# Start-up order of the attention stage: split load of the first input rows, and earlier statistics and normalisation of batch 0

A Trainium2 kernel in raw Bass, reviewed for correctness before it was run.

## The reference

~~~python
import numpy as np
import jax
import jax.numpy as jnp
def _softmax(x, axis=-1):
    return jax.nn.softmax(x, axis=axis)
def _gelu(x):
    return jax.nn.gelu(x, approximate=True)
def _silu(x):
    return jax.nn.silu(x)
def _sigmoid(x):
    return jax.nn.sigmoid(x)
def _layernorm(x, axis=-1, eps=1e-05):
    m = jnp.mean(x, axis=axis, keepdims=True)
    v = jnp.var(x, axis=axis, keepdims=True)
    return (x - m) / jnp.sqrt(v + eps)
def _scatter_add(tgt, idx, src, axis=0):
    return tgt.at[idx].add(src)
def _segment_sum(src, seg, n):
    return jax.ops.segment_sum(src, seg, n)
kernel_name = 'mk_xattn_ffn_d2_seqx_r4_18616d'
def setup_inputs(seed: int=0):
    np.random.seed(seed)
    _w = jnp.asarray
    def _rec_inputs():
        import jax
        import jax.numpy as jnp
        _rk = jax.random.key(seed)
        x = 7.22e-05 + 1 * jax.random.normal(jax.random.fold_in(_rk, 1), (32, 100, 256), jnp.float32)
        _lenS = 100 - jax.random.randint(jax.random.fold_in(_rk, 7), (32,), 0, max(1, 100 // 4) + 1, jnp.int32)
        _lenS2 = 361 - jax.random.randint(jax.random.fold_in(_rk, 8), (32,), 0, max(1, 361 // 4) + 1, jnp.int32)
        _ctx_1024P = jax.random.normal(jax.random.fold_in(_rk, 11), (32, 16, 256), jnp.float32)
        _ctx_1024c = jax.random.dirichlet(jax.random.fold_in(_rk, 511), 0.3 * jnp.ones((16,), jnp.float32), (32, 361))
        _ctx_1024t = jnp.einsum('bsk,bkd->bsd', _ctx_1024c, _ctx_1024P)
        _ctx_1024t = _ctx_1024t * jax.lax.rsqrt(jnp.mean(jnp.square(_ctx_1024t)) + 1e-12) * 0.953939
        ctx_1024 = 4.13588e-05 + 0.999923 * (_ctx_1024t + 0.3 * jax.random.normal(jax.random.fold_in(_rk, 611), (32, 361, 256), jnp.float32))
        return (x, ctx_1024)
    x, ctx_1024 = _rec_inputs()
    def _L0_xattn_setup():
        import jax, jax.numpy as jnp
        import numpy as np
        B, LQ, LK, D = (4, 512, 512, 256)
        H = 16
        HD = D // H
        key = jax.random.key(seed)
        ks = jax.random.split(key, 4)
        std = 0.02
        return {'x': jax.random.normal(ks[0], (B, LQ, D), dtype=jnp.float32), 'text_input': jax.random.normal(ks[1], (B, LK, D), dtype=jnp.float32), 'Wq': jax.random.normal(ks[2], (D, D), dtype=jnp.float32) * std, 'bq': jnp.zeros((D,), dtype=jnp.float32), 'Wkv': jax.random.normal(ks[3], (D, 2 * D), dtype=jnp.float32) * std, 'bkv': jnp.zeros((2 * D,), dtype=jnp.float32)}
    _L0_xattn_all = _L0_xattn_setup()
    _L0_xattn_in = {k: v for k, v in _L0_xattn_all.items() if k in ('Wq', 'bq', 'Wkv', 'bkv')}
    del _L0_xattn_all
    def _L0_ffn_setup():
        import jax, jax.numpy as jnp
        import numpy as np
        E, D, F = (8, 256, 1024)
        LN_EPS = 1e-05
        key = jax.random.key(seed)
        k = jax.random.split(key, 8)
        x = jax.random.normal(k[0], (4, 512, D), jnp.float32)
        centroids = jax.random.normal(k[1], (E, D), jnp.float32) * 0.1
        ln_g = jnp.ones((E, D), jnp.float32)
        ln_b = jnp.zeros((E, D), jnp.float32)
        w1 = jax.random.normal(k[2], (E, F, D), jnp.float32) * (1.0 / np.sqrt(D))
        b1 = jnp.zeros((E, F), jnp.float32)
        w2 = jax.random.normal(k[3], (E, D, F), jnp.float32) * (1.0 / np.sqrt(F))
        b2 = jnp.zeros((E, D), jnp.float32)
        return {'input_features': x, 'centroids': centroids, 'ln_g': ln_g, 'ln_b': ln_b, 'w1': w1, 'b1': b1, 'w2': w2, 'b2': b2}
    _L0_ffn_all = _L0_ffn_setup()
    _L0_ffn_in = {k: v for k, v in _L0_ffn_all.items() if k in ('centroids', 'ln_g', 'ln_b', 'w1', 'b1', 'w2', 'b2')}
    del _L0_ffn_all
    def _L1_xattn_setup():
        import jax, jax.numpy as jnp
        import numpy as np
        DIM_Q = 256
        DIM_V = 256
        NUM_HEADS = 8
        LN_EPS = 1e-05
        def _layernorm(x, gamma, beta):
            mu = jnp.mean(x, axis=-1, keepdims=True)
            var = jnp.mean((x - mu) ** 2, axis=-1, keepdims=True)
            return (x - mu) * jax.lax.rsqrt(var + LN_EPS) * gamma + beta
        key = jax.random.key(seed)
        ks = jax.random.split(key, 12)
        B, NQ, NK = (4, 256, 1024)
        s_in = 1.0 / np.sqrt(DIM_Q)
        s_v = 1.0 / np.sqrt(DIM_V)
        return {'Q': jax.random.normal(ks[0], (B, NQ, DIM_Q), dtype=jnp.float32), 'K': jax.random.normal(ks[1], (B, NK, DIM_Q), dtype=jnp.float32), 'Wq': jax.random.uniform(ks[2], (DIM_V, DIM_Q), jnp.float32, -s_in, s_in), 'bq': jax.random.uniform(ks[3], (DIM_V,), jnp.float32, -s_in, s_in), 'Wk': jax.random.uniform(ks[4], (DIM_V, DIM_Q), jnp.float32, -s_in, s_in), 'bk': jax.random.uniform(ks[5], (DIM_V,), jnp.float32, -s_in, s_in), 'Wv': jax.random.uniform(ks[6], (DIM_V, DIM_Q), jnp.float32, -s_in, s_in), 'bv': jax.random.uniform(ks[7], (DIM_V,), jnp.float32, -s_in, s_in), 'Wo': jax.random.uniform(ks[8], (DIM_V, DIM_V), jnp.float32, -s_v, s_v), 'bo': jax.random.uniform(ks[9], (DIM_V,), jnp.float32, -s_v, s_v), 'g0': jnp.ones((DIM_V,), jnp.float32), 'b0': jnp.zeros((DIM_V,), jnp.float32), 'g1': jnp.ones((DIM_V,), jnp.float32), 'b1': jnp.zeros((DIM_V,), jnp.float32)}
    _L1_xattn_all = _L1_xattn_setup()
    _L1_xattn_in = {k: v for k, v in _L1_xattn_all.items() if k in ('Wq', 'bq', 'Wk', 'bk', 'Wv', 'bv', 'Wo', 'bo', 'g0', 'b0', 'g1', 'b1')}
    del _L1_xattn_all
    def _L1_ffn_setup():
        import jax, jax.numpy as jnp
        import numpy as np
        TOP_K = 2
        EPS = 1e-09
        key = jax.random.key(seed)
        ks = jax.random.split(key, 6)
        B, T, D, H, E = (4, 512, 256, 512, 8)
        x = jax.random.normal(ks[0], (B, T, D), dtype=jnp.float32)
        Wg = jax.random.normal(ks[1], (E, D), dtype=jnp.float32) * 0.02
        W1 = jax.random.normal(ks[2], (E, 2 * H, D), dtype=jnp.float32) * 0.02
        b1 = jax.random.normal(ks[3], (E, 2 * H), dtype=jnp.float32) * 0.02
        Wo = jax.random.normal(ks[4], (D, H), dtype=jnp.float32) * 0.02
        bo = jax.random.normal(ks[5], (D,), dtype=jnp.float32) * 0.02
        return {'x': x, 'Wg': Wg, 'W1': W1, 'b1': b1, 'Wo': Wo, 'bo': bo}
    _L1_ffn_all = _L1_ffn_setup()
    _L1_ffn_in = {k: v for k, v in _L1_ffn_all.items() if k in ('Wg', 'W1', 'b1', 'Wo', 'bo')}
    del _L1_ffn_all
    return {'x': x, 'ctx_1024': ctx_1024, 'L0_xattn_Wq': _L0_xattn_in['Wq'], 'L0_xattn_bq': _L0_xattn_in['bq'], 'L0_xattn_Wkv': _L0_xattn_in['Wkv'], 'L0_xattn_bkv': _L0_xattn_in['bkv'], 'L0_ffn_centroids': _L0_ffn_in['centroids'], 'L0_ffn_ln_g': _L0_ffn_in['ln_g'], 'L0_ffn_ln_b': _L0_ffn_in['ln_b'], 'L0_ffn_w1': _L0_ffn_in['w1'], 'L0_ffn_b1': _L0_ffn_in['b1'], 'L0_ffn_w2': _L0_ffn_in['w2'], 'L0_ffn_b2': _L0_ffn_in['b2'], 'L1_xattn_Wq': _L1_xattn_in['Wq'], 'L1_xattn_bq': _L1_xattn_in['bq'], 'L1_xattn_Wk': _L1_xattn_in['Wk'], 'L1_xattn_bk': _L1_xattn_in['bk'], 'L1_xattn_Wv': _L1_xattn_in['Wv'], 'L1_xattn_bv': _L1_xattn_in['bv'], 'L1_xattn_Wo': _L1_xattn_in['Wo'], 'L1_xattn_bo': _L1_xattn_in['bo'], 'L1_xattn_g0': _L1_xattn_in['g0'], 'L1_xattn_b0': _L1_xattn_in['b0'], 'L1_xattn_g1': _L1_xattn_in['g1'], 'L1_xattn_b1': _L1_xattn_in['b1'], 'L1_ffn_Wg': _L1_ffn_in['Wg'], 'L1_ffn_W1': _L1_ffn_in['W1'], 'L1_ffn_b1': _L1_ffn_in['b1'], 'L1_ffn_Wo': _L1_ffn_in['Wo'], 'L1_ffn_bo': _L1_ffn_in['bo']}
def reference(x, ctx_1024, L0_xattn_Wq, L0_xattn_bq, L0_xattn_Wkv, L0_xattn_bkv, L0_ffn_centroids, L0_ffn_ln_g, L0_ffn_ln_b, L0_ffn_w1, L0_ffn_b1, L0_ffn_w2, L0_ffn_b2, L1_xattn_Wq, L1_xattn_bq, L1_xattn_Wk, L1_xattn_bk, L1_xattn_Wv, L1_xattn_bv, L1_xattn_Wo, L1_xattn_bo, L1_xattn_g0, L1_xattn_b0, L1_xattn_g1, L1_xattn_b1, L1_ffn_Wg, L1_ffn_W1, L1_ffn_b1, L1_ffn_Wo, L1_ffn_bo):
    import jax
    import jax.numpy as jnp
    def _L0_xattn_ref(x, text_input, Wq, bq, Wkv, bkv):
        import jax, jax.numpy as jnp
        import numpy as np
        B, LQ, LK, D = (4, 512, 512, 256)
        H = 16
        HD = D // H
        b, lq, d = x.shape
        lk = text_input.shape[1]
        Q = x @ Wq + bq
        KV = text_input @ Wkv + bkv
        K, V = jnp.split(KV, 2, axis=-1)
        Q = Q.reshape(b, lq, H, HD)
        K = K.reshape(b, lk, H, HD)
        V = V.reshape(b, lk, H, HD)
        scale = 1.0 / jnp.sqrt(jnp.asarray(HD, dtype=Q.dtype))
        scores = jnp.einsum('bqhd,bkhd->bhqk', Q, K) * scale
        attn = jax.nn.softmax(scores, axis=-1)
        out = jnp.einsum('bhqk,bkhd->bqhd', attn, V)
        return out.reshape(b, lq, d)
    def _L0_ffn_ref(input_features, centroids, ln_g, ln_b, w1, b1, w2, b2):
        import jax, jax.numpy as jnp
        import numpy as np
        E, D, F = (8, 256, 1024)
        LN_EPS = 1e-05
        x = input_features.reshape(-1, D)
        aff = jax.lax.stop_gradient(x) @ centroids.T
        assign = jnp.argmax(aff, axis=1)
        onehot = jax.nn.one_hot(assign, E, dtype=x.dtype)
        mu = jnp.mean(x, axis=-1, keepdims=True)
        var = jnp.mean((x - mu) ** 2, axis=-1, keepdims=True)
        xhat = (x - mu) * jax.lax.rsqrt(var + LN_EPS)
        xn = xhat[None, :, :] * ln_g[:, None, :] + ln_b[:, None, :]
        h = jax.nn.relu(jnp.einsum('etd,efd->etf', xn, w1) + b1[:, None, :])
        y = x[None, :, :] + jnp.einsum('etf,edf->etd', h, w2) + b2[:, None, :]
        alpha = jax.nn.sigmoid(x @ centroids.T)
        a = alpha.T[:, :, None]
        gated = a * y + (1.0 - a) * x[None, :, :]
        out = jnp.einsum('te,etd->td', onehot, gated)
        return out.reshape(input_features.shape)
    def _L1_xattn_ref(Q, K, Wq, bq, Wk, bk, Wv, bv, Wo, bo, g0, b0, g1, b1):
        import jax, jax.numpy as jnp
        import numpy as np
        DIM_Q = 256
        DIM_V = 256
        NUM_HEADS = 8
        LN_EPS = 1e-05
        def _layernorm(x, gamma, beta):
            mu = jnp.mean(x, axis=-1, keepdims=True)
            var = jnp.mean((x - mu) ** 2, axis=-1, keepdims=True)
            return (x - mu) * jax.lax.rsqrt(var + LN_EPS) * gamma + beta
        B, NQ, _ = Q.shape
        NK = K.shape[1]
        H = NUM_HEADS
        dh = DIM_V // H
        q = Q @ Wq.T + bq
        k = K @ Wk.T + bk
        v = K @ Wv.T + bv
        qh = q.reshape(B, NQ, H, dh)
        kh = k.reshape(B, NK, H, dh)
        vh = v.reshape(B, NK, H, dh)
        scores = jnp.einsum('bqhd,bkhd->bhqk', qh, kh) / np.sqrt(DIM_V).astype(np.float32)
        A = jax.nn.softmax(scores, axis=-1)
        oh = qh + jnp.einsum('bhqk,bkhd->bqhd', A, vh)
        O = oh.reshape(B, NQ, DIM_V)
        O = _layernorm(O, g0, b0)
        O = O + jax.nn.relu(O @ Wo.T + bo)
        O = _layernorm(O, g1, b1)
        return O
    def _L1_ffn_ref(x, Wg, W1, b1, Wo, bo):
        import jax, jax.numpy as jnp
        import numpy as np
        TOP_K = 2
        EPS = 1e-09
        E = Wg.shape[0]
        gate_logits = jnp.einsum('btd,ed->bte', x, Wg)
        gate_scores = jax.nn.softmax(gate_logits, axis=-1)
        topk_val, topk_idx = jax.lax.top_k(gate_scores, TOP_K)
        topk_val = topk_val / (topk_val.sum(axis=-1, keepdims=True) + EPS)
        comb = (jax.nn.one_hot(topk_idx, E, dtype=x.dtype) * topk_val[..., None]).sum(axis=-2)
        out = jnp.zeros_like(x)
        for e in range(E):
            h = jnp.einsum('btd,hd->bth', x, W1[e]) + b1[e]
            a, b = jnp.split(h, 2, axis=-1)
            g = a * jax.nn.sigmoid(b)
            eo = jnp.einsum('bth,dh->btd', g, Wo) + bo
            out = out + eo * comb[..., e:e + 1]
        return out
    x = x + _L0_xattn_ref(_layernorm(x, axis=-1), ctx_1024, L0_xattn_Wq, L0_xattn_bq, L0_xattn_Wkv, L0_xattn_bkv)
    x = x + _L0_ffn_ref(_layernorm(x, axis=-1), L0_ffn_centroids, L0_ffn_ln_g, L0_ffn_ln_b, L0_ffn_w1, L0_ffn_b1, L0_ffn_w2, L0_ffn_b2)
    x = x + _L1_xattn_ref(_layernorm(x, axis=-1), ctx_1024, L1_xattn_Wq, L1_xattn_bq, L1_xattn_Wk, L1_xattn_bk, L1_xattn_Wv, L1_xattn_bv, L1_xattn_Wo, L1_xattn_bo, L1_xattn_g0, L1_xattn_b0, L1_xattn_g1, L1_xattn_b1)
    x = x + _L1_ffn_ref(_layernorm(x, axis=-1), L1_ffn_Wg, L1_ffn_W1, L1_ffn_b1, L1_ffn_Wo, L1_ffn_bo)
    return x
_drawn_inputs = setup_inputs
def setup_inputs(seed=0):
    import zlib
    import numpy as np
    out = dict(_drawn_inputs(seed))
    spreads = {'L0_xattn_bq': (0.0, 0.509),
     'L0_xattn_bkv': (0.0, 0.1),
     'L0_ffn_ln_g': (1.0, 0.2),
     'L0_ffn_ln_b': (0.0, 0.276),
     'L0_ffn_b1': (0.0, 0.274),
     'L0_ffn_b2': (0.0, 0.1),
     'L1_xattn_g0': (1.0, 0.2),
     'L1_xattn_b0': (0.0, 0.1),
     'L1_xattn_g1': (1.0, 0.2),
     'L1_xattn_b1': (0.0, 0.1)}
    factors = {'L0_xattn_Wq': 2.819,
     'L1_xattn_Wk': 6.525,
     'L1_xattn_bk': 64.0,
     'L1_xattn_bo': 5.473,
     'L1_ffn_Wg': 2.957,
     'L1_ffn_b1': 37.882,
     'L1_ffn_bo': 6.379}
    for name, (base, spread) in spreads.items():
        noise = np.random.default_rng([zlib.crc32(name.encode()), seed]).standard_normal(out[name].shape)
        drawn = base * np.exp(spread * noise) if base else spread * noise
        out[name] = jnp.asarray(drawn.astype(out[name].dtype))
    for name, factor in factors.items():
        out[name] = (out[name] * factor).astype(out[name].dtype)
    return out
~~~

## The kernel before

This version passed the check below.

Parts that the change does not touch are left out, as marked.

~~~python
from contextlib import ExitStack
import concourse.bass as bass
from concourse import mybir
ALU = mybir.AluOpType
ACT = mybir.ActivationFunctionType
F32 = mybir.dt.float32
BF16 = mybir.dt.bfloat16
F32R = mybir.dt.float32r
I32 = mybir.dt.int32
AX_X = mybir.AxisListType.X
NB, LQ, LK, D = 32, 100, 361, 256
DC = D // 128
LKP = LK + LK % 2
KTILES = [(0, 121), (121, 120), (241, 120)]
E = 8
F = 1024
FC = F // 128
GH = F // 2
TOK = NB * LQ
FLAT = TOK // 128
LN_EPS = 1e-5
def slot_tiles(pairs):
# ... lines 23 to 25 left out
NTMAX = 64
EARLY, LISTED = 4, 1
KEPT = {"before": [LQ, LQ], "ones": [128, 128], "run": [128, E, NB], "pref": [LQ, E], "tile_no": [128, NTMAX],
        "tok_no": [LQ, 1], "ident": [128, 128]}
class Batch:
# ... lines 31 to 37 left out
    def plus(self, k):
        q = self.p + k
        return Batch(self.r + q // 2, q % 2, self.low + k)
def fixed(b):
    return Batch(b // 2, b % 2, b)
LOOP_FROM, LOOP_TO = 4, NB - 4
ROWS = 32
GROUPS = 128 // ROWS
def run_steps(engine, step):
    def peeled(t):
        step(fixed(t + 2).plus(-2), 0 <= t + 1 < NB, t + 2 < NB, 0 <= t < NB, 0 <= t - 1 < NB)
    for t in range(-1, LOOP_FROM):
        peeled(t)
# ... lines 51 to 55 left out
def stage_semaphore(nc, sems, name):
    sems.append(nc.alloc_semaphore(name=name))
# ... lines 58 to 72 left out
def attention(nc, layer, t, env):
    H = 16 if layer == 0 else 8
    HD = D // H
    HT = ROWS // HD
    PER = DC * HT
    VW = 32 if layer == 0 else 64
    HG = 128 // VW
    NG = H // HG
    NP = H // 2
    NS = 3
    AHEAD = 5 + layer
    SCALE = 0.25 if layer == 0 else 1.0 / 16.0
    LAG = 2 * layer
    RC = layer * DC
    X = env["X"]
# ... lines 88 to 94 left out
    POS = {head_at(pos): pos for pos in range(H)}
    sems = []
    with ExitStack() as ctx:
        def sb(name, shape, dt=F32):
            return ctx.enter_context(nc.sbuf_tensor(tag + name, shape, dt))
        def sem(name):
            return stage_semaphore(nc, sems, tag + name)
# ... lines 102 to 121 left out
        QM = [sb(f"QM{p}", [128, DC, HT, LQ], F32R) for p in range(2)]
        QL = sb("QL", [128, DC, HT, LQ], F32R)
        KF = sb("KF", [128, DC, LKP])
        KT = [sb(f"KT{p}", [128, DC, LKP], F32R) for p in range(2)]
        KL = [sb(f"KL{p}", [128, DC, LKP], F32R) for p in range(2)]
        V = [sb(f"V{p}", [128, 3, H, VW]) for p in range(2)]
# ... lines 128 to 130 left out
        MXM = sb("MXM", [128, DC, HT, LQ], BF16) if layer == 0 else mxT[:].unsqueeze(2)
        Pr = sb("Pr", [128, 3, H * LQ])
        wk, wv = (Pr[:, k, 0:DC * D].rearrange("p (c d) -> p c d", c=DC) for k in range(2))
        avs = sb("avs", [128, NG, LQ])
        oT = avs
        rs = sb("rs", [LQ, H])
        o = sb("o", [LQ, D])
        st = sb("st", [LQ, 6])
        NL = 2 if layer == 0 else 4
        APPLIED = (0, 1) if layer == 0 else (0, 3)
        mv = [sb(f"mv{k}", [LQ, 2]) for k in range(NL)]
        ve = [sb(f"ve{k}", [LQ, 1]) for k in range(NL)]
        rstd = [sb(f"rstd{k}", [LQ, 2 if layer == 0 and k == 1 else 1]) for k in range(NL)]
        nmr = [sb(f"nmr{k}", [LQ, 1]) for k in range(NL)]
        if layer == 0:
            xp = sb("xp", [LQ, D])
            var2 = sb("var2", [LQ, 1])
            rstd2 = sb("rstd2", [LQ, 1])
        keep = sb("keep", [LQ, D])
        rows = sb("rows", [128, DC, E])
        if layer == 1:
            wo = sb("wo", [128, DC, D])
            g0b, b0b, g1b, b1b, bob = (sb(n, [LQ, D]) for n in ("g0b", "b0b", "g1b", "b1b", "bob"))
            qtok = [sb(f"qtok{p}", [LQ, D]) for p in range(2)]
            o1 = sb("o1", [LQ, D])
            o2 = sb("o2", [LQ, D])
            o3 = sb("o3", [LQ, D])
            yg = [sb(f"yg{p}", [LQ, D]) for p in range(2)]
            gidx = [sb(f"gidx{p}", [LQ, 1], I32) for p in range(2)]
        ST = ctx.enter_context(nc.psum_tensor(tag + "ST", [128, GROUPS, 512], F32))
        SM = ctx.enter_context(nc.psum_tensor(tag + "SM", [128, 2, 512], F32))
        M0 = ctx.enter_context(nc.psum_tensor(tag + "M0", [128, 512], F32))
        M1 = ctx.enter_context(nc.psum_tensor(tag + "M1", [128, 512], F32))
        wk_loaded = sem("wk_loaded")
        wv_loaded = sem("wv_loaded")
        first_low = sem("first_low")
        w_high = sem("w_high")
        w_split = sem("w_split")
        ch_ready = sem("ch_ready")
        cl_ready = sem("cl_ready")
        AFF = (RC + DC) * LQ
        loaded = sem("loaded")
        rest_loaded = sem("rest_loaded")
        xp_ready = sem("xp_ready")
        x_loaded = sem("x_loaded")
        x_rest_loaded = sem("x_rest_loaded")
        ct_loaded = [sem(f"ct_loaded{p}") for p in range(2)]
        pads_set = sem("pads_set")
        xh_ready = sem("xh_ready")
        xT_ps = sem("xT_ps")
        xT_sb = sem("xT_sb")
        q_ps = sem("q_ps")
        k_ps = sem("k_ps")
        v_ps = sem("v_ps")
        qf_ready = sem("qf_ready")
        q_hi_ready = sem("q_hi_ready")
        q_lo_ready = sem("q_lo_ready")
        ql_ready = sem("ql_ready")
        kt_ready = sem("kt_ready")
        kl_ready = sem("kl_ready")
        qm_ready = sem("qm_ready")
        k_evac = sem("k_evac")
        v_evac = sem("v_evac")
        qtok_ready = sem("qtok_ready")
        qtok_used = sem("qtok_used")
        sm_ps = sem("sm_ps")
        max_done = sem("max_done")
        mxr_ready = sem("mxr_ready")
        mxT_ps = sem("mxT_ps")
        mxT_ready = sem("mxT_ready")
        mxm_ready = sem("mxm_ready")
        st_ps = sem("st_ps")
        exp_done = sem("exp_done")
        av_ps = sem("av_ps")
        avs_copied = sem("avs_copied")
        avt_ps = sem("avt_ps")
        norm_read = sem("norm_read")
        var_ready = [sem(f"var_ready{k}") for k in range(NL)]
        rstd_ready = [sem(f"rstd_ready{k}") for k in range(NL)]
        nmr_ready = [sem(f"nmr_ready{k}") for k in range(NL)]
        var2_ready = sem("var2_ready")
        rstd2_ready = sem("rstd2_ready")
        attended_ready = sem("attended_ready")
        x_done = sem("x_done")
        qtok_biased = sem("qtok_biased")
        bias_ready = sem("bias_ready")
        keep_ready = sem("keep_ready")
        keep_stored = sem("keep_stored")
        x_stored = sem("x_stored")
        w1_loaded = sem("w1_loaded")
        dve_own = [sem(f"dve_own{k}") for k in range(3)]
        dve_turns = sem("dve_turns")
        pool_turns = env["pool_turns"]
        o1_ready = sem("o1_ready")
        o3_ready = sem("o3_ready")
        x3_ready = sem("x3_ready")
        oT_ps = sem("oT_ps")
        oT_sb = sem("oT_sb")
        wo_ps = sem("wo_ps")
        wo_used = sem("wo_used")
        yg_loaded = [sem(f"yg_loaded{p}") for p in range(2)]
        x2_done = sem("x2_done")
        gidx_ready = sem("gidx_ready")
        first = [(bq, t["bq"]), (bk, t["bk"]), (ident, t["ident"]), (wq, t["wq"])]
        if layer == 0:
            first += [(mask, t["mask"])]
        rest = [(bvb, t["bv"].partition_broadcast(LQ)), (rows, t["rows"])]
        if layer == 0:
            rest += [(env["kept"][n], t[n]) for n in KEPT]
        if layer == 1:
            rest += [(wo, t["wo"])]
            rest += [(w, t[n].partition_broadcast(LQ))
                     for w, n in ((g0b, "g0"), (b0b, "b0"), (g1b, "g1"), (b1b, "b1"), (bob, "bo"))]
        FIRST_LOADED = 16 * len(first)
        REST_LOADED = 16 * len(rest)
        block = ctx.enter_context(nc.Block())
        @block.sync
        def _(sp):
            def load(b):
                if b.low >= 2:
                    sp.wait_ge(cl_ready, b.count(1, -1))
                if b.low == 2:
                    sp.wait_ge(first_low, 1)
                sp.dma_start(ct[b.p][:], t["ctx"][bass.ds(b.at, 1)].rearrange("o p c k -> p (o c) k")
                             ).then_inc(ct_loaded[b.p], 16)
            def store(b):
                sp.wait_ge(keep_ready, b.count(1, 1))
                sp.dma_start(t["keep"][bass.ds(b.at * LQ, LQ), :], keep[:]).then_inc(keep_stored, 16)
                if layer == 1:
                    sp.wait_ge(x3_ready, b.count(1, 1))
                    sp.dma_start(t["x_rows"][bass.ds(b.at * LQ, LQ), :],
                                 X[0:LQ, bass.ds(b.at, 1), :].rearrange("q o d -> q (o d)")).then_inc(x_stored, 16)
            sp.dma_start(wk, t["wk"]).then_inc(wk_loaded, 16)
            load(fixed(0))
            sp.dma_start(wv, t["wv"]).then_inc(wv_loaded, 16)
            if layer == 0:
                sp.dma_start(X[0:LQ, 0:4], t["x"][0:4].rearrange("b q d -> q b d")).then_inc(x_loaded, 16)
            for dst, src in first:
                sp.dma_start(dst[:], src).then_inc(loaded, 16)
            load(fixed(1))
            for dst, src in rest:
                sp.dma_start(dst[:], src).then_inc(rest_loaded, 16)
            if layer == 0:
                sp.dma_start(X[0:LQ, 4:NB], t["x"][4:NB].rearrange("b q d -> q b d")).then_inc(x_rest_loaded, 16)
            for b in range(2, AHEAD):
                load(fixed(b))
            with sp.Fori(0, E) as i:
                for p in range(2):
                    load(Batch(i, p, p).plus(AHEAD))
                    store(Batch(i, p, p))
                sp.dma_start(env["w1"][:, bass.ds(i, 1)].rearrange("p o c f -> p (o c f)"),
                             t["w1"][:, bass.ds(i, 1)].rearrange("p o c f -> p (o c f)")).then_inc(w1_loaded, 16)
            with sp.Fori(E, (NB - 6) // 2) as i:
                for p in range(2):
                    load(Batch(i, p, p).plus(AHEAD))
                    store(Batch(i, p, p))
            for b in range(NB - 6, NB):
                if b + AHEAD < NB:
                    load(fixed(b + AHEAD))
                store(fixed(b))
            sp.wait_ge(keep_stored, 16 * NB)
            if layer == 1:
                sp.wait_ge(x_stored, 16 * NB)
            sp.wait_ge(w1_loaded, 16 * E)
        @block.tensor
        def _(pe):
            def summed(out, pairs):
                steps = [(c, lhs, rhs) for c in range(DC) for lhs, rhs in pairs]
                for k, (c, lhs, rhs) in enumerate(steps):
                    last = nc.tensor.matmul(out, lhs(c), rhs(c), start=(k == 0), stop=(k == len(steps) - 1))
                return last
            def project_k(b, h):
                def w(weights):
                    return lambda c: weights[:, c, h * 128:(h + 1) * 128]
                def x(context):
                    return lambda c: context[b.p][:, c, :]
                summed(M1[:, 0:LKP], [(w(wkh), x(ch)), (w(wkh), x(cl)), (w(wkl), x(ch))]).then_inc(k_ps, 1)
            def project_v(b, kt, M, c0):
                k0, n = KTILES[kt]
                def x(context):
                    return lambda c: context[b.p][:, c, k0:k0 + n]
                def w(weights):
                    return lambda c: weights[:, c, :]
# ... lines 314 to 420 left out
            def free_m0(nxt, fr):
                if fr:
                    pe.wait_ge(v_evac, nxt.count(2, 2))
                    if layer == 1:
                        pe.wait_ge(qtok_ready, nxt.count(1, 1))
            def start_k(nxt, nxt2, prev, tail):
                pe.wait_ge(v_evac, nxt.count(2, 1))
                if tail:
                    pe.wait_ge(wo_used, prev.count(1, 1))
                first_k(nxt2)
            def step(b, fr, ahead, back, tail):
                nxt, nxt2, prev = b.plus(1), b.plus(2), b.plus(-1)
                def rows_of(*pairs):
                    if fr:
# ... lines 435 to 471 left out
                if ahead:
                    start_k(nxt, nxt2, prev, tail)
                rows_of(*((7,), ())[layer])
                if back:
# ... lines 476 to 480 left out
            pe.wait_ge(first_low, 1)
            first_k(fixed(0))
            pe.wait_ge(w_split, 2)
            pe.wait_ge(loaded, FIRST_LOADED)
            pe.wait_ge(pads_set, 4)
            run_steps(pe, step)
            if layer == 1:
                for b in (NB, NB + 1):
                    pe.wait_ge(wo_used, b)
                    out_transposes(fixed(b), False, True)
                    out_product(fixed(b), False, True)
        @block.scalar
        def _(act):
# ... lines 494 to 581 left out
                    front(b.plus(1))
                if ahead:
                    high_context(b.plus(2))
                if fr:
                    copy_k(b.plus(1), 1)
                if back:
                    max_columns(b)
                if fr:
                    projected(b.plus(1))
                if back:
                    act.wait_ge(av_ps, b.count(1))
                for s in range(NS):
                    if back:
                        n = KTILES[s][1]
                        act.wait_ge(st_ps, b.count(NS, s + 1))
                        nc.scalar.activation(Pr[0:n, s, :].rearrange("p (r q) -> p r q", r=GROUPS),
                                             ST[0:n, :, 0:PER * LQ], ACT.Exp, scale=SCALE).then_inc(exp_done, 1)
                    if fr and s == 0:
                        values_out(b.plus(1))
                    if tail and layer == 0 and s == 1:
                        attended_rows(b.plus(-1))
                    if tail and s == 2:
                        prev = b.plus(-1)
                        copy_out(prev, 0, RC + DC if prev.low >= LAG else DC)
                    if tail and layer == 0 and s == 2:
                        kept(b.plus(-1))
                    if ahead and s == 2:
                        input_rows(b.plus(2))
                if back:
                    act.wait_ge(av_ps, b.count(1, 1))
                    act.wait_ge(avt_ps, b.count(1))
                    nc.scalar.activation(avs[:], M0[:, 0:NG * LQ].rearrange("p (g q) -> p g q", g=NG), ACT.Copy
                                         ).then_inc(avs_copied, 1)
                if ahead:
                    copy_k(b.plus(2), 0)
                if layer == 1 and tail and b.plus(-2).low >= 0:
                    kept(b.plus(-2))
            act.wait_ge(wk_loaded, 16)
            nc.scalar.activation(wkh[:], wk, ACT.Copy).then_inc(w_high, 1)
            high_context(fixed(0))
            act.wait_ge(wv_loaded, 16)
            nc.scalar.activation(wvh[:], wv, ACT.Copy).then_inc(w_high, 1)
            act.wait_ge(loaded, FIRST_LOADED)
            act.wait_ge(pads_set, 4)
            copy_k(fixed(0), 0)
            input_rows(fixed(0))
            run_steps(act, step)
            if layer == 1:
                copy_out(fixed(NB), DC, 2 * DC)
                kept(fixed(NB - 1))
                copy_out(fixed(NB + 1), DC, 2 * DC)
        @block.gpsimd
        def _(pool):
            def wait_apart():
                pool.sem_inc(pool_turns, 1)
            def power(k, b):
                pool.wait_ge(var_ready[k], b.count(1, 1))
                if k in APPLIED:
                    pool.wait_ge(xh_ready if k == 0 else keep_ready, b.count(1))
                n = rstd[k].shape[1]
                nc.gpsimd.tensor_tensor(rstd[k][:], ve[k][:].to_broadcast([LQ, n]), powers[:, 0:n], ALU.pow
                                        ).then_inc(rstd_ready[k], 1)
                if k in APPLIED:
                    pool.wait_ge(rstd_ready[k], b.count(1, 1))
                    wait_apart()
                    if layer == 0 and k == 1:
                        nc.gpsimd.tensor_scalar(var2[:], mv[k][:, 1:2], rstd[k][:, 1:2], LN_EPS, ALU.mult, ALU.add
                                                ).then_inc(var2_ready, 1)
                    nc.gpsimd.tensor_scalar(nmr[k][:], mv[k][:, 0:1], rstd[k][:, 0:1], -1.0, ALU.mult, ALU.mult
                                            ).then_inc(nmr_ready[k], 1)
                if layer == 0 and k == 1:
                    pool.wait_ge(var2_ready, b.count(1, 1))
                    nc.gpsimd.tensor_tensor(rstd2[:], var2[:], powers[:, 0:1], ALU.pow).then_inc(rstd2_ready, 1)
            def xrow(b):
                return X[0:LQ, bass.ds(b.at, 1), :].rearrange("q o d -> q (o d)")
            def value_bias(b):
                if b.low == 0:
                    pool.wait_ge(rest_loaded, REST_LOADED)
                pool.wait_ge(xh_ready, b.count(1, 1))
                wait_apart()
                nc.gpsimd.tensor_tensor(xrow(b), xrow(b), bvb[:], ALU.add).then_inc(bias_ready, 1)
            def attended(b):
                pool.wait_ge(norm_read, b.count(1, 1))
                pool.wait_ge(bias_ready, b.count(1, 1))
                wait_apart()
                nc.gpsimd.tensor_tensor(xrow(b), xrow(b), o[:], ALU.add).then_inc(attended_ready, 1)
            def attended_twice(b):
                pool.wait_ge(xp_ready, b.count(1, 1))
                wait_apart()
                nc.gpsimd.tensor_tensor(xrow(b), xrow(b), xp[:], ALU.add).then_inc(x_done, 1)
# ... lines 672 to 728 left out
            def step(b, fr, ahead, back, tail):
                nxt, nxt2, prev, prev2 = b.plus(1), b.plus(2), b.plus(-1), b.plus(-2)
                ends = layer == 1 and tail and prev2.low >= 0
                if back and layer == 0:
                    masked_max(b)
                if ends:
                    power(2, prev2)
                if tail and layer == 0:
                    attended(prev)
                if tail and layer == 0:
                    power(1, prev)
                if tail and layer == 1:
                    power(1, prev)
                if fr:
                    low_parts(nxt)
                if ahead and layer == 1:
                    if tail:
                        pool.wait_ge(o1_ready, prev.count(1, 1))
                    low_context(nxt2)
                if ends:
                    residual1(prev2)
                if ahead:
                    power(0, nxt2)
                if ahead and layer == 0:
                    low_context(nxt2)
                if tail and layer == 0:
                    attended_twice(prev)
                if ahead and layer == 1 and nxt2.low + 1 < NB:
                    gather_rows(nxt2.plus(1))
                if fr:
                    masked_low(nxt)
                if ends:
                    power(3, prev2)
                if fr and layer == 0:
                    value_bias(nxt)
                if fr and layer == 1:
                    query_bias(nxt)
                if ahead and layer == 1 and nxt2.low + 1 < NB:
                    gather(nxt2.plus(1))
                if back and layer == 1:
                    queries_added(b)
            if layer == 1:
                for b in range(2):
                    gather_rows(fixed(b))
                    gather(fixed(b))
            nc.gpsimd.memset(powers[:, 0:1], -0.5)
            nc.gpsimd.memset(powers[:, 1:2], -1.0)
            nc.gpsimd.memset(ones_bf[:], 1.0).then_inc(pads_set, 1)
            nc.gpsimd.memset(V[0][:], 0.0).then_inc(pads_set, 1)
            pool.wait_ge(ch_ready, 1)
            nc.gpsimd.tensor_tensor(cl[0][:, 1], ct[0][:, 1], ch[0][:, 1], ALU.subtract).then_inc(cl_ready, 1)
            nc.gpsimd.memset(V[1][:], 0.0).then_inc(pads_set, 1)
            pool.wait_ge(loaded, FIRST_LOADED)
            pool.wait_ge(pads_set, 3)
            for p in range(2):
                nc.gpsimd.memset(V[p][:, :, :, HD:HD + 1], 1.0)
            if layer == 0:
                nc.gpsimd.tensor_copy(mask_bf[:], mask[:])
            nc.gpsimd.tensor_scalar(neg_ident[:], ident[0:LQ, 0:LQ], -1.0 / HD, 0.0, ALU.mult, ALU.add
                                    ).then_inc(pads_set, 1)
            pool.wait_ge(pads_set, 4)
            power(0, fixed(0))
            run_steps(pool, step)
            if layer == 1:
                power(2, fixed(NB - 1))
                residual1(fixed(NB - 1))
                power(3, fixed(NB - 1))
        @block.vector
        def _(dve):
            V_ = nc.vector
            link = Links(dve, dve_own[0])
            def wait_apart():
                dve.sem_inc(dve_turns, 1)
            def norm_stats(k, b, src):
                moments(src)
                variance(k, b)
            def moments(src):
                wait_apart()
                link.counted(V_.bn_stats(st[:], src))
            def variance(k, b):
                link.settled()
                if k in APPLIED:
                    dve.wait_ge(nmr_ready[k], b.count(1))
                wait_apart()
                link(V_.bn_aggr(mv[k][:], st[:]))
                V_.tensor_scalar(ve[k][:], mv[k][:, 1:2], LN_EPS, None, ALU.add).then_inc(var_ready[k], 1)
            def rstd_of(k, b):
                dve.wait_ge(rstd_ready[k], b.count(1, 1))
            def xrow(b):
                return X[0:LQ, bass.ds(b.at, 1), :].rearrange("q o d -> q (o d)")
            def input_stats(b):
                if layer == 1:
                    dve.wait_ge(yg_loaded[b.p], b.r * 16 + 16)
                    V_.scalar_tensor_tensor(xrow(b), yg[b.p][:], env["alpha"][:, bass.ds(b.at, 1)], xrow(b),
                                            ALU.mult, ALU.add).then_inc(x2_done, 1)
                    dve.wait_ge(x2_done, b.count(1, 1))
                norm_stats(0, b, xrow(b))
            def masked_queries(b):
                dve.wait_ge(qf_ready, b.count(1, 1))
                if b.low >= 2:
                    dve.wait_ge(st_ps, b.count(NS, -NS))
                V_.tensor_tensor(
                    QM[b.p][:], qf[:].unsqueeze(2).to_broadcast([128, DC, HT, LQ]),
                    mask[:].unsqueeze(1).unsqueeze(3).to_broadcast([128, DC, HT, LQ]), ALU.mult).then_inc(qm_ready, 1)
            def maxima(b, j):
# ... lines 834 to 870 left out
            def tail1a(b):
                dve.wait_ge(oT_ps, b.count(1))
                dve.wait_ge(wo_used, b.count(1))
                link(scaled(o1[:], 1, o[:], g0b[:]))
            def tail1c(b):
                rstd_of(1, b)
                shifted(o1[:], 1, b0b[:]).then_inc(o1_ready, 1)
                dve.wait_ge(o1_ready, b.count(1, 1))
            def take_product(b, out, routed):
                dve.wait_ge(wo_ps, b.count(1, 1))
                if out:
                    last = V_.tensor_tensor(o2[:], M1[0:LQ, 0:D], bob[:], ALU.add)
                if routed:
                    last = V_.tensor_copy(
                        env["aff"][:, bass.ds(b.plus(-LAG).at, 1), :].rearrange("q o e -> q (o e)"),
                        M1[0:LQ, AFF:AFF + E])
                last.then_inc(wo_used, 1)
            def tail1b(b):
                dve.wait_ge(wo_used, b.count(1, 1))
                link(V_.scalar_tensor_tensor(o2[:], o2[:], 0.0, o1[:], ALU.max, ALU.add))
                norm_stats(2, b, o2[:])
                dve.wait_ge(x3_ready, b.count(1))
                link(scaled(o3[:], 2, o2[:], g1b[:]))
            def end1(b, part):
                if part == 0:
                    rstd_of(2, b)
                    shifted(o3[:], 2, b1b[:]).then_inc(o3_ready, 1)
                else:
                    dve.wait_ge(x3_ready, b.count(1, 1))
                    norm_stats(3, b, xrow(b))
            def step0(b, fr, ahead, back, tail):
                nxt, nxt2, prev = b.plus(1), b.plus(2), b.plus(-1)
                if fr:
                    masked_queries(nxt)
                for j in range(NP):
                    if tail and j == 6:
                        take_product(prev, False, True)
                    if fr:
                        maxima(nxt, j)
                    if tail and j == 0:
                        residual(prev)
                        residual_stats(prev)
                    if ahead and j == 1:
                        moments(xrow(nxt2))
                    if ahead and j == 2:
                        variance(0, nxt2)
                if fr:
                    repeat_max(nxt)
                if back:
                    normalise(b)
            def step1(b, fr, ahead, back, tail):
                nxt, nxt2, prev, prev2 = b.plus(1), b.plus(2), b.plus(-1), b.plus(-2)
                ends = tail and prev2.low >= 0
                if tail:
                    residual(prev)
                    residual_stats(prev)
                for j in range(NP):
                    if fr:
                        maxima(nxt, j)
                    if tail and j == 0:
                        tail1a(prev)
                        tail1c(prev)
                    if ends and j == 2:
                        end1(prev2, 0)
                    if ahead and j == 2:
                        input_stats(nxt2)
                    if tail and j == 2:
                        take_product(prev, True, prev.low >= 2)
                    if ends and j == 2:
                        end1(prev2, 1)
                if fr:
                    repeat_max(nxt)
                if back:
                    normalise(b)
                if tail:
                    tail1b(prev)
            step = (step0, step1)[layer]
            dve.wait_ge(w_high, 1)
            V_.tensor_tensor(wkl[:], wk, wkh[:], ALU.subtract).then_inc(w_split, 1)
            dve.wait_ge(ch_ready, 1)
            V_.tensor_tensor(cl[0][:, 0], ct[0][:, 0], ch[0][:, 0], ALU.subtract).then_inc(first_low, 1)
            dve.wait_ge(loaded, FIRST_LOADED)
            dve.wait_ge(w_high, 2)
            V_.tensor_tensor(wvl[:], wv, wvh[:], ALU.subtract).then_inc(w_split, 1)
            if layer == 0:
                dve.wait_ge(x_loaded, 16)
            input_stats(fixed(0))
            run_dve(dve, step, link, dve_own, OWN_PER_ROUND[layer])
            if layer == 1:
                end1(fixed(NB - 1), 0)
                end1(fixed(NB - 1), 1)
                take_product(fixed(NB), False, True)
                take_product(fixed(NB + 1), False, True)
    end_stage(nc, sems)
def run_dve(dve, step, link, own, per):
    def peeled(t):
        step(fixed(t + 2).plus(-2), 0 <= t + 1 < NB, t + 2 < NB, 0 <= t < NB, 0 <= t - 1 < NB)
    for t in range(-1, LOOP_FROM):
        peeled(t)
    with dve.Fori(LOOP_FROM // 2, LOOP_TO // 2) as i:
        link.sem, link.base, link.n = own[1], (i - LOOP_FROM // 2) * per, 0
        for p in range(2):
            step(Batch(i, p, LOOP_FROM + p), True, True, True, True)
        assert link.n == per, link.n
    link.sem, link.base, link.n = own[2], 0, 0
    for t in range(LOOP_TO, NB + 1):
        peeled(t)
OWN_PER_ROUND = (10, 24)
def routing(nc, layer, t, env):
    NT = (NT0, NT1)[layer]
    tag = f"r{layer}_"
    BE = NB * E
    sems = []
    with ExitStack() as ctx:
        def sb(name, shape, dt=F32):
            return ctx.enter_context(nc.sbuf_tensor(tag + name, shape, dt))
        def sem(name):
            return stage_semaphore(nc, sems, tag + name)
        before, ones, run, pref, tile_no, tok_no, ident = (env["kept"][n] for n in KEPT)
        top = sb("top", [LQ, NB])
        w = sb("w", [LQ, NB, E])
        pr = sb("pr", [LQ, NB, E])
        M = [sb(f"M{k}", [LQ, NB, E]) for k in range(2)]
        MM = sb("MM", [LQ, NB, E])
        pos = sb("pos", [LQ, NB, E])
        tot = sb("tot", [128, E, NB])
        upto = sb("upto", [128, E, NB])
        cmp2 = sb("cmp2", [128, NTMAX, E])
        count = sb("count", [128, E], I32)
        ntile = sb("ntile", [128, E], I32)
# ... lines 1001 to 1029 left out
        PS = ctx.enter_context(nc.psum_tensor(tag + "PS", [128, 4, 512], F32))
# ... lines 1031 to 1046 left out
        AFF = env["aff"]
# ... lines 1048 to 1095 left out
        def _(dve):
            V_ = nc.vector
# ... lines 1098 to 1151 left out
            for k in range(layer + 1):
# ... lines 1153 to 1164 left out
                for half in range(2):
                    H = NB // 2
# ... lines 1167 to 1194 left out
def expert_tiles(nc, t, env):
    NT = NT0
    G = FC
    SECOND = 16 * len(env["second"])
    tag = "e0_"
    sems = []
    with ExitStack() as ctx:
        def sb(name, shape, dt=F32):
            return ctx.enter_context(nc.sbuf_tensor(tag + name, shape, dt))
        def sem(name):
            return stage_semaphore(nc, sems, tag + name)
# ... lines 1206 to 1218 left out
        PX = ctx.enter_context(nc.psum_tensor(tag + "PX", [128, 512], F32))
        PH = ctx.enter_context(nc.psum_tensor(tag + "PH", [128, 2, 2, 4, 128], F32))
        PY = ctx.enter_context(nc.psum_tensor(tag + "PY", [128, 2, 512], F32))
# ... lines 1222 to 1348 left out
        def _(dve):
            V_ = nc.vector
# ... lines 1351 to 1397 left out
def gated_tiles(nc, t, env):
    NT = NT1
    G = GH // 128
    DEEP = 4
    RING = 4
    FIRST = 3
    tag = "g1_"
    sems = []
    with ExitStack() as ctx:
        def sb(name, shape, dt=F32):
            return ctx.enter_context(nc.sbuf_tensor(tag + name, shape, dt))
        def sem(name):
            return stage_semaphore(nc, sems, tag + name)
# ... lines 1411 to 1422 left out
        GR = [w1[:, p, 0, :].rearrange("q (k f) -> q k f", k=2) for p in range(RING)]
# ... lines 1424 to 1427 left out
        PX = ctx.enter_context(nc.psum_tensor(tag + "PX", [128, 512], F32))
        PH = ctx.enter_context(nc.psum_tensor(tag + "PH", [128, 2, 2, 512], F32))
        PT = ctx.enter_context(nc.psum_tensor(tag + "PT", [128, 512], F32))
        PY = ctx.enter_context(nc.psum_tensor(tag + "PY", [128, 2, 512], F32))
# ... lines 1432 to 1459 left out
        SMALL = 16 * len(small)
# ... lines 1461 to 1638 left out
        def _(dve):
            V_ = nc.vector
# ... lines 1641 to 1721 left out
def program(nc, t):
    t["keep"] = nc.dram_tensor("keep_rows", (TOK, D), F32, kind="Internal").ap()
    t["gated"] = nc.dram_tensor("gated_rows", (NT1 * 128, GH), F32, kind="Internal").ap()
    t["x_rows"] = nc.dram_tensor("x_rows", (TOK, D), F32, kind="Internal").ap()
    t["lists"] = nc.dram_tensor("lists", (4, NB, LQ), F32, kind="Internal").ap()
    t["out_rows"] = t["out"].rearrange("b q d -> (b q) d")
    with ExitStack() as ctx:
        def sb(name, shape, dt=F32):
            return ctx.enter_context(nc.sbuf_tensor(name, shape, dt))
        X = sb("X", [128, NB, D])
# ... lines 1732 to 1738 left out
        pool_turns = ctx.enter_context(nc.semaphore("pool_turns"))
# ... lines 1740 to 1744 left out
        for layer in range(2):
            ys = nc.dram_tensor("tile_rows", (NT0 * 128, D), F32, kind="Internal").ap() if layer == 0 else None
# ... lines 1747 to 1752 left out
            with ExitStack() as inner:
                if layer == 0:
                    second = inner.enter_context(nc.sbuf_tensor("w2", [128, E, FC, D], F32))
                    env["second"] = [(second[:, e], mine["w2"][:, e]) for e in range(E)]
                else:
                    second = X[:].rearrange("p b d -> p (b d)").rearrange("p (e f) -> p e f", e=E)
                    env["second"] = [(second, mine["b1"].partition_broadcast(128))]
                    env["high"] = inner.enter_context(nc.sbuf_tensor("w1_high", [128, E, DC, F], F32R))
                    env["low"] = nc.alloc_sbuf_tensor_at("w1_low", [128, E, DC, F], F32R, offset=env["w1_at"])
                    env["split"] = inner.enter_context(nc.semaphore("w1_split"))
                env["second_buf"] = second
                env["second_loaded"] = inner.enter_context(nc.semaphore(f"second_loaded{layer}"))
# ... lines 1765 to 1771 left out
def constants():
# ... lines 1773 to 1778 left out
    return {
# ... lines 1780 to 1782 left out
        "run": np.tile((np.arange(NB) > 0).astype(np.float32), (128, E, 1)),
# ... lines 1784 to 1821 left out
def kernel(**inputs):
# ... lines 1823 to 1828 left out
    t = {n[3:]: nc.dram_tensor(n, v.shape, mybir.dt.from_np(v.dtype), kind="ExternalInput").ap()
         for n, v in arrays.items()}
    t["out"] = nc.dram_tensor("out", (NB, LQ, D), F32, kind="ExternalOutput").ap()
# ... lines 1832 to 1834 left out
~~~

## The change

The change shortens the prologue of each attention stage. In layer 0, batch 0 of `x` gets its own small DMA ahead of `wv`, and batches 1 to 3 follow under a new semaphore `x_more_loaded`. The Vector engine then computes batch 0's layer-norm statistics before it waits for the constants. The Pool engine raises them to the power -1/2 before the remaining pad and constant set-up, and the Scalar engine normalises batch 0 before it waits for the pads.

~~~diff
--- before.py
+++ after.py
@@ -172,8 +172,9 @@
         loaded = sem("loaded")
         rest_loaded = sem("rest_loaded")
         xp_ready = sem("xp_ready")
         x_loaded = sem("x_loaded")
+        x_more_loaded = sem("x_more_loaded")
         x_rest_loaded = sem("x_rest_loaded")
         ct_loaded = [sem(f"ct_loaded{p}") for p in range(2)]
         pads_set = sem("pads_set")
         xh_ready = sem("xh_ready")
@@ -261,13 +262,15 @@
                     sp.dma_start(t["x_rows"][bass.ds(b.at * LQ, LQ), :],
                                  X[0:LQ, bass.ds(b.at, 1), :].rearrange("q o d -> q (o d)")).then_inc(x_stored, 16)
             sp.dma_start(wk, t["wk"]).then_inc(wk_loaded, 16)
             load(fixed(0))
+            if layer == 0:
+                sp.dma_start(X[0:LQ, 0:1], t["x"][0:1].rearrange("b q d -> q b d")).then_inc(x_loaded, 16)
             sp.dma_start(wv, t["wv"]).then_inc(wv_loaded, 16)
-            if layer == 0:
-                sp.dma_start(X[0:LQ, 0:4], t["x"][0:4].rearrange("b q d -> q b d")).then_inc(x_loaded, 16)
             for dst, src in first:
                 sp.dma_start(dst[:], src).then_inc(loaded, 16)
+            if layer == 0:
+                sp.dma_start(X[0:LQ, 1:4], t["x"][1:4].rearrange("b q d -> q b d")).then_inc(x_more_loaded, 16)
             load(fixed(1))
             for dst, src in rest:
                 sp.dma_start(dst[:], src).then_inc(rest_loaded, 16)
             if layer == 0:
@@ -621,11 +624,11 @@
             high_context(fixed(0))
             act.wait_ge(wv_loaded, 16)
             nc.scalar.activation(wvh[:], wv, ACT.Copy).then_inc(w_high, 1)
             act.wait_ge(loaded, FIRST_LOADED)
-            act.wait_ge(pads_set, 4)
             copy_k(fixed(0), 0)
             input_rows(fixed(0))
+            act.wait_ge(pads_set, 4)
             run_steps(act, step)
             if layer == 1:
                 copy_out(fixed(NB), DC, 2 * DC)
                 kept(fixed(NB - 1))
@@ -776,8 +779,9 @@
             nc.gpsimd.memset(ones_bf[:], 1.0).then_inc(pads_set, 1)
             nc.gpsimd.memset(V[0][:], 0.0).then_inc(pads_set, 1)
             pool.wait_ge(ch_ready, 1)
             nc.gpsimd.tensor_tensor(cl[0][:, 1], ct[0][:, 1], ch[0][:, 1], ALU.subtract).then_inc(cl_ready, 1)
+            power(0, fixed(0))
             nc.gpsimd.memset(V[1][:], 0.0).then_inc(pads_set, 1)
             pool.wait_ge(loaded, FIRST_LOADED)
             pool.wait_ge(pads_set, 3)
             for p in range(2):
@@ -786,9 +790,8 @@
                 nc.gpsimd.tensor_copy(mask_bf[:], mask[:])
             nc.gpsimd.tensor_scalar(neg_ident[:], ident[0:LQ, 0:LQ], -1.0 / HD, 0.0, ALU.mult, ALU.add
                                     ).then_inc(pads_set, 1)
             pool.wait_ge(pads_set, 4)
-            power(0, fixed(0))
             run_steps(pool, step)
             if layer == 1:
                 power(2, fixed(NB - 1))
                 residual1(fixed(NB - 1))
@@ -910,8 +913,10 @@
                     if tail and j == 0:
                         residual(prev)
                         residual_stats(prev)
                     if ahead and j == 1:
+                        if nxt2.low == 1:
+                            dve.wait_ge(x_more_loaded, 16)
                         moments(xrow(nxt2))
                     if ahead and j == 2:
                         variance(0, nxt2)
                 if fr:
@@ -948,14 +953,14 @@
             dve.wait_ge(w_high, 1)
             V_.tensor_tensor(wkl[:], wk, wkh[:], ALU.subtract).then_inc(w_split, 1)
             dve.wait_ge(ch_ready, 1)
             V_.tensor_tensor(cl[0][:, 0], ct[0][:, 0], ch[0][:, 0], ALU.subtract).then_inc(first_low, 1)
+            if layer == 0:
+                dve.wait_ge(x_loaded, 16)
+            input_stats(fixed(0))
             dve.wait_ge(loaded, FIRST_LOADED)
             dve.wait_ge(w_high, 2)
             V_.tensor_tensor(wvl[:], wv, wvh[:], ALU.subtract).then_inc(w_split, 1)
-            if layer == 0:
-                dve.wait_ge(x_loaded, 16)
-            input_stats(fixed(0))
             run_dve(dve, step, link, dve_own, OWN_PER_ROUND[layer])
             if layer == 1:
                 end1(fixed(NB - 1), 0)
                 end1(fixed(NB - 1), 1)
~~~

## The check

The check is the build for the chip, then a run in the instruction-level simulator with its race detector on. The run must end, and the outputs must be finite and agree with the reference within bounds. The ways it can end:

A. it passes
B. a data race: two accesses to the same memory (SBUF, PSUM or DRAM) that nothing orders, a PSUM bank conflict among them
C. a semaphore race: a wait that different increments can meet, or an increment or clear that is not ordered with a wait and can change what the wait sees
D. deadlock or hang: instructions wait on each other for ever, whether the build finds the cycle, the simulator stops, or the run times out
E. NaN or inf turns up in an output or on the way
F. wrong values: finite, but they differ from the reference by more than the check allows
G. a read of memory that was never written or still holds another tile's data, or an access out of bounds
H. the build refuses the kernel: no space, an operand or instruction that the hardware rules do not allow, or a check of the builder such as low-precision accumulation
I. the chip stops the program with an error

## The review, before the run

**Least trusted place: `power(0, fixed(0))` on Pool.** It computes `tensor_tensor(rstd[0], ve[0], powers[:, 0:1], ALU.pow)`. The exponent column is written on the same engine by `nc.gpsimd.memset(powers[:, 0:1], -0.5)`, which carries no increment. The next instruction that signals is the `ones_bf` memset, which raises `pads_set` to 1.

In the old order `pool.wait_ge(pads_set, 4)` stood directly before the call, so the memset was known to be complete. In the new order Pool passes these waits between the memset and the read:
- `ch_ready >= 1`, raised by ACT's `high_context(fixed(0))`.
- `var_ready[0] >= 1`, raised by DVE's `input_stats(fixed(0))`.
- `xh_ready >= b.count(1)`, which is 0 for batch 0 and so orders nothing.

Neither live wait leads back to the memset. DVE reaches `var_ready[0]` through `w_high`, `ch_ready`, `x_loaded` and its own links. In layer 1 it goes through `yg_loaded[0]`, whose gather Pool issues before the memset. No visible line of that chain waits on `pads_set` or `cl_ready`. The first Pool wait on `pads_set` (value 3) now comes after the read.

What remains is program order, with three Pool instructions in between: the `ones_bf` memset, the `V[0]` memset and the `cl[0][:, 1]` subtract. The Trainium skill's GPSIMD Engine Reference says that completion gates only whatever waits on the semaphore and does not hold back the next Pool instruction. Its stale-read case is across cores. Here each core reads partitions that it wrote itself, so the value is probably right.

The kernel, however, never relies on program order for such a pair elsewhere in the visible code:
- `power` waits on `rstd_ready` before reading `rstd`.
- It waits on `var2_ready` even with the `nmr` instruction in between.
- `pool.wait_ge(pads_set, 3)` guards a same-engine overwrite of `V`.
- On DVE, `link.settled()` guards `st` even with `maxima` calls in between.

That pattern fits a race detector that wants a wait for same-engine dependencies at any distance.

**X split.** DVE waits `x_loaded >= 16` before batch 0. `x_more_loaded >= 16` is waited at `nxt2.low == 1`, which occurs at t = -1, where b.low = -1, `ahead` is true and j = 1. Batches 2 and 3 follow on the same engine. ACT and Pool reach those rows through `var_ready`, `nmr_ready` and `xh_ready`. The slices 0:1, 1:4 and 4:NB are disjoint and complete. The wait for 4:NB is in lines left out and is untouched.

**Deadlock.** SP issues the first loads without waits, since `load(0)` and `load(1)` have low < 2. DVE's `input_stats(0)` needs `nmr_ready[0] >= 0` and nothing from Pool except the earlier gather. Pool then finishes `power`, sets `pads_set` to 3 and then 4, and releases PE and ACT. ACT's `copy_k(0,0)` needs PE's `first_k(0)`, which precedes PE's pads wait. No cycle was found.

**ACT pads wait.** It still precedes `run_steps`, where `values_out` first writes `V`. By name and call, `copy_k` and `input_rows` concern keys and normalised rows, not `V`, `ones_bf` or `neg_ident`. Their bodies are not shown.

**DVE order.** `wvl` moves after the statistics. PE still waits `w_split >= 2`, so the `wv` alias inside `Pr` is read before ACT's exponentials overwrite it. `input_stats` uses nothing from `first`. The link sequence on `dve_own[0]` is unchanged, and the count assertions apply only to the loop.

**Semaphores and space.** There is one more semaphore per attention stage, about 82 in layer 1. `pads_set` is incremented only by Pool, four times in order. No buffer is added.

**Numerics.** The same operations run on the same operands, so nothing changes if the exponent is present.

Chances: A 22%, B 68%, C 2%, D 2%, E 1%, F 1%, G 2%, H 1%, I 1%.

Forecast: B

## The result

The version failed with a data race.

~~~text
RaceCondition: Single-core race (core 0)
READ(a0_powers) without proper synchronization with prior op WRITE(a0_powers) which is Pool instruction #5, but this READ is only synchronized with Pool instructions through #4.
Prior Instruction I-3231 :  PL Memset out=[dt.float32@a0_powers_set:[[2, 100], [1, 1]]] mode=Const constant=3204448256 
Current Instruction I-3239 :  PL TensorTensor wait:S[a0_xh_ready]>=0 out=[dt.float32@a0_rstd0_set:[[1, 100], [1, 1]]] in=[dt.float32@a0_ve0_set:[[1, 100], [1, 1]], dt.float32@a0_powers_set:[[2, 100], [1, 1]]] op=AluOpType.pow  update:S[a0_rstd_ready0]++1
~~~

## The repair

A later version passed the same check. Against the failing version:

~~~diff
--- before.py
+++ after.py
@@ -774,18 +774,19 @@
                 for b in range(2):
                     gather_rows(fixed(b))
                     gather(fixed(b))
             nc.gpsimd.memset(powers[:, 0:1], -0.5)
             nc.gpsimd.memset(powers[:, 1:2], -1.0)
             nc.gpsimd.memset(ones_bf[:], 1.0).then_inc(pads_set, 1)
             nc.gpsimd.memset(V[0][:], 0.0).then_inc(pads_set, 1)
             pool.wait_ge(ch_ready, 1)
             nc.gpsimd.tensor_tensor(cl[0][:, 1], ct[0][:, 1], ch[0][:, 1], ALU.subtract).then_inc(cl_ready, 1)
+            pool.wait_ge(pads_set, 1)
             power(0, fixed(0))
             nc.gpsimd.memset(V[1][:], 0.0).then_inc(pads_set, 1)
             pool.wait_ge(loaded, FIRST_LOADED)
             pool.wait_ge(pads_set, 3)
             for p in range(2):
                 nc.gpsimd.memset(V[p][:, :, :, HD:HD + 1], 1.0)
             if layer == 0:
                 nc.gpsimd.tensor_copy(mask_bf[:], mask[:])
             nc.gpsimd.tensor_scalar(neg_ident[:], ident[0:LQ, 0:LQ], -1.0 / HD, 0.0, ALU.mult, ALU.add
~~~

## Why

**The fault.** The change moves `power(0, fixed(0))` up the Pool engine's start-up code, past the wait that ordered one of its operands.

In the passing version Pool ran `pool.wait_ge(pads_set, 4)` and then, on the next line, `power(0, fixed(0))`. In the failing version the call stands directly after the `cl[0][:, 1]` subtract. Both `pool.wait_ge(pads_set, 3)` and `pool.wait_ge(pads_set, 4)` now come after it.

**The two accesses.** The write is `nc.gpsimd.memset(powers[:, 0:1], -0.5)`, which carries no increment. The message gives its constant as 3204448256, which is 0xBF000000, the fp32 pattern of -0.5.

The read is the `ALU.pow` instruction in `power`. `rstd[0]` is one column wide in layer 0, so `n` is 1 and the operand is `powers[:, 0:1]`. The message shows a read one column wide, with a partition step of 2, over 100 partitions, and the prefix `a0_` places it in layer 0.

**Why nothing orders them.** Between the two, Pool passes three waits:
- `ch_ready >= 1`, which comes from the Scalar engine.
- `var_ready[0] >= 1`, which comes from the Vector engine. In the lines printed, that engine gets there by waiting on `w_high`, `ch_ready` and `x_loaded`, on `nmr_ready[0]` at the value 0, and on its own link. None of these follows the memset on Pool.
- `xh_ready >= b.count(1)`, which is 0 for batch 0. The message prints it as `wait:S[a0_xh_ready]>=0`, and such a wait orders nothing.

The checker does not take program order on Pool as completion. It numbers the memset Pool instruction #5 and reports that the read is synchronized only "through #4". Three further Pool compute instructions lie between the second `powers` memset and the read, and they did not help.

**The repair.** One line is added before the call: `pool.wait_ge(pads_set, 1)`. The first increment of `pads_set` is on the `ones_bf` memset, which follows both `powers` memsets on Pool. The checker counts synchronization as a prefix of an engine's compute instructions, so a wait that covers the `ones_bf` memset covers the earlier memsets too. The value 1 is enough because only Pool raises `pads_set`, and `ones_bf` is the first to do so.

By what the pages state, this should be a real ordering and do more than quiet the check (no chip run is shown). Pool is held until a later instruction of its own has completed. By the Trainium skill's GPSIMD Engine Reference that needs all eight cores, each of which takes instructions in order. The early call stays early: the `V[1]` memset and the wait on `loaded` are still behind it.

The repair diff touches nothing else. The passing version keeps the split load of `X` with `x_more_loaded`, the Scalar engine's later wait on `pads_set`, and the Vector engine's earlier `input_stats(fixed(0))`. Those parts therefore did not have to change for the check to pass.

**Not settled.** The Pool instructions numbered 1 to 4 are not identified. The report stops at layer 0. Layer 1 runs the same lines and the repair covers it as well, but no run shows layer 1 failing by itself. Moving the call below `pool.wait_ge(pads_set, 3)` should also order the pair, at the cost of the earlier start (not run).

## On a chip

Probably only the checker objects: the stale read that the Trainium skill's GPSIMD Engine Reference reports needs a Pool instruction to read partitions that a different core wrote in the preceding one. Here both instructions use the same slice `powers[:, 0:1]`, so each core reads what it wrote itself, with other instructions in between. No chip run is shown, and no page promises that the same-core case is safe.

## The review in hindsight

The review was right and named the exact pair, though its count of three Pool instructions in between leaves out the second `powers` memset. The deciding step was to list every wait Pool passes between the memset and the read and follow each back to its source: "Neither live wait leads back to the memset." It also worked out that the `xh_ready` wait has the value 0 and "so orders nothing", which the message confirms as `>=0`.

It kept apart two questions that are easily mixed. The value would probably be right, since each core reads its own partitions, and yet the race detector could still object. It settled the second from the kernel's own habit of waiting on same-engine results, such as `rstd_ready` before `rstd` is read and `var2_ready` with an instruction in between.

Its clearance of the `X` split, the Scalar engine's moved wait and the Vector engine's new order held up, because the repaired version keeps all three and passes.

## What to carry to other kernels

When an instruction is moved earlier in an engine's prologue, list its operands and the waits it has jumped over, and check that each operand's writer is still covered by a wait that remains in front. A writer on the same engine counts too: this race detector does not accept program order on Pool, even with several instructions in between. A wait whose value works out to 0 for the first batch orders nothing. In the repair, a wait on the increment of a later Pool memset satisfied the checker for an earlier Pool memset that has no increment; do not carry that over to a DMA or a sequencer-only instruction such as a nop without checking what its increment signals.
